# A change to a kernel

A Trainium2 kernel in raw Bass. Each change is traced through the code before it is run; then its result is given, and at the end why.

## The inputs

The reference program's inputs, by name, type and shape:

~~~text
r_dense: float32 [512, 128]
ids: int32 [512, 26]
tbl_0: float32 [12500, 128]
tbl_1: float32 [125000, 128]
tbl_2: float32 [1250, 128]
tbl_3: float32 [12500, 128]
tbl_4: float32 [1000, 128]
tbl_5: float32 [1000, 128]
tbl_6: float32 [1000, 128]
tbl_7: float32 [12500, 128]
tbl_8: float32 [12500, 128]
tbl_9: float32 [1250, 128]
tbl_10: float32 [12500, 128]
tbl_11: float32 [1250, 128]
tbl_12: float32 [1000, 128]
tbl_13: float32 [1250, 128]
tbl_14: float32 [1250, 128]
tbl_15: float32 [1250, 128]
tbl_16: float32 [1000, 128]
tbl_17: float32 [12500, 128]
tbl_18: float32 [1250, 128]
tbl_19: float32 [12500, 128]
tbl_20: float32 [12500, 128]
tbl_21: float32 [1250, 128]
tbl_22: float32 [1250, 128]
tbl_23: float32 [1000, 128]
tbl_24: float32 [1250, 128]
tbl_25: float32 [1250, 128]
W_top1: float32 [479, 512]
b_top1: float32 [512]
W_top2: float32 [512, 256]
b_top2: float32 [256]
W_top3: float32 [256, 1]
~~~

## The kernel

This version passes the check below.

~~~python
from contextlib import ExitStack
import concourse.bass as bass
from concourse import mybir
P = 128
BATCH = 512
TILES = BATCH // P
D = 128
SIZES = [12500, 125000, 1250, 12500, 1000, 1000, 1000, 12500, 12500, 1250, 12500, 1250, 1000, 1250, 1250, 1250, 1000,
         12500, 1250, 12500, 12500, 1250, 1250, 1000, 1250, 1250]
FIELDS = len(SIZES)
PLACES = FIELDS + 1
PAD = 32
SAMPLES = 4
H1 = 512
H2 = 256
ONEHOT = [4, 5, 6, 12, 16, 23, 2, 9, 11, 13, 14, 15]
K_OH = len(ONEHOT)
OH_ROWS = P
OH_CHUNKS = [-(-SIZES[f] // OH_ROWS) for f in ONEHOT]
KINDS = sorted(set(OH_CHUNKS))
TWO = 2
PAIRS = K_OH // TWO
UNITS = 2 * PAIRS
UNIT_CHUNKS = [OH_CHUNKS[TWO * (n // 2)] // 2 for n in range(UNITS)]
assert all(OH_CHUNKS[TWO * p] == OH_CHUNKS[TWO * p + 1] and OH_CHUNKS[TWO * p] % 2 == 0 for p in range(PAIRS))
MOST = max(UNIT_CHUNKS)
TABLES = 3
IDS = 2
HEADED = 2
HEAD = 2
PARTS = 3
HOTS = 4
GRAMS_FIRST = {40: 1, 42: 2, 45: 3, 47: 4, 52: 5}
LAYER1_FIRST = {49: 1, 50: 2}
LAYER2_FIRST = {54: 1}
ACT_EVERY = 5
DENSE_AFTER = 5
COPIED_AFTER = 8
ROWS_AFTER = {3: [(0, 0), (0, 1)], 5: [(0, 2), (0, 3)], 7: [(1, 0)], 8: [(1, 1)], 9: [(1, 2)], 10: [(1, 3)], 11: [(2, 0)]}
GATHERED = [f for f in range(FIELDS) if f not in ONEHOT]
PLACE_FIELDS = ONEHOT + GATHERED
FIRST = 1 + K_OH
ROW_TILES = TILES
LOOKUP_BANKS = 6
GROUPS = [(a, min(4, PLACES - a)) for a in range(FIRST, PLACES, 4)]
CHUNKS = 3
QUADS = P // PAD
LOW = FIELDS - QUADS * CHUNKS
SMALL = LOW - QUADS * CHUNKS
HIGH_ROWS = [LOW + CHUNKS * (g + 1) for g in range(QUADS)]
LOW_ROWS = [LOW - CHUNKS * g for g in range(QUADS)]
LOW_AT = [PAD - n for n in LOW_ROWS]
SMALL_AT = [PAD * (QUADS - SMALL + n) + HIGH_ROWS[QUADS - SMALL + n] for n in range(SMALL)]
MOVES = QUADS + SMALL
SHARED_MOVES = 3
PIECES = H2 // P
BLOCKS = H1 // P
BIAS_AT = PAD + HIGH_ROWS[1]
HALVES = 2
COUPLE = 2
COUPLED = PAD + FIELDS
GRAM_BANKS = 4
BANK = 512
QH = P // SAMPLES // HALVES
ACT_SAMPLES = 2
WARM_UP = 24
LOW_PARTS = {(n, 3): (n + 1, 0, UNIT_CHUNKS[n + 1]) for n in range(1, UNITS - 1)}
LOW_PARTS.update({(0, 0): (0, 0, HEAD), (0, 2): (0, HEAD, UNIT_CHUNKS[0]), (0, 3): (1, 0, HEAD),
                  (1, 1): (1, HEAD, UNIT_CHUNKS[1])})
def timeline():
    steps = []
    for i in range(UNITS):
        steps.append(("onehot", 0, i))
        steps += [("rows", t, g) for t, g in ROWS_AFTER.get(i, [])]
    steps += [("gram", 0, 0), ("gram", 0, 1), ("dense", 0, 0), ("rows", 2, 1), ("gram", 1, 0), ("rows", 2, 2),
              ("rows", 2, 3), ("gram", 1, 1), ("layer1", 0, 0), ("layer1", 0, 1), ("gram", 2, 0), ("layer2", 0, 0),
              ("gram", 2, 1), ("dense", 1, 0), ("layer1", 1, 0), ("layer1", 1, 1),
              ("rows", 3, 0), ("rows", 3, 1), ("dense", 2, 0), ("rows", 3, 2), ("rows", 3, 3),
              ("layer1", 2, 0), ("layer1", 2, 1), ("gram", 3, 0), ("gram", 3, 1), ("layer2", 1, 0), ("layer2", 2, 0),
              ("dense", 3, 0), ("layer1", 3, 0), ("layer2", 3, 0), ("turn", 0, 0), ("layer3", 3, 0)]
    return steps
STEPS = timeline()
def banks_filled(step):
    return sum(kind == "rows" for kind, _, _ in STEPS[:STEPS.index(step) + 1])
def first_hot(n):
    return sum(UNIT_CHUNKS[:n])
def split_parts(i, c):
    return i + min(i, HEADED) + (1 if i >= HEADED or c < HEAD else 2)
def by_both(t, u):
    return t == TILES - 1 and u % 2 == 1
def units_ready(t, u):
    if by_both(t, u):
        return u // 2 + 1
    return t + 1 + (u // 2 if t == TILES - 1 else 0)
def by_scalar(k):
    return k % ACT_EVERY == ACT_EVERY - 1
def hots_made(k, scalar):
    return sum(by_scalar(x) == scalar for x in range(k + 1))
def dlrm_tower(nc, dense, ids, ids_oh, tbls, small, w1, w2, tail, ends, out):
    f32, f32r, i32 = mybir.dt.float32, mybir.dt.float32r, mybir.dt.int32
    ALU, ACT = mybir.AluOpType, mybir.ActivationFunctionType
    with ExitStack() as ctx:
        def sb(name, shape, dt=f32):
            return ctx.enter_context(nc.sbuf_tensor(name, shape, dt))
        def pb(name, shape):
            return ctx.enter_context(nc.psum_tensor(name, shape, f32))
        def sem(name):
            return ctx.enter_context(nc.semaphore(name))
        idx = sb("idx", [P, TILES, len(GATHERED)], i32)
        dense_t = sb("dense_t", [D, BATCH])
        rows = sb("rows", [P, ROW_TILES, len(GATHERED), D])
        XT = sb("XT", [P, BATCH, PAD])
        Zt = sb("Zt", [P, TILES, CHUNKS, P])
        Zlow = sb("Zlow", [LOW, 2, LOW, P])
        w1_sb = sb("w1_sb", [P, CHUNKS + 1, H1])
        w2_sb = sb("w2_sb", [P, BLOCKS, H2])
        tail_sb = sb("tail_sb", [P, 2, PIECES])
        ident = sb("ident", [P, P])
        h2 = sb("h2", [P, PIECES, P])
        ends_sb = sb("ends_sb", [P, 2, H2])
        h2_sum_sb = sb("h2_sum_sb", [P, H2])
        y_column = sb("y_column", [P, TILES - 1])
        y = sb("y", [1, P])
        y_rows = sb("y_rows", [TILES - 1, P])
        ids_bc = sb("ids_bc", [OH_ROWS, IDS, TWO * BATCH], i32)
        rownum_i = sb("rownum_i", [OH_ROWS, len(KINDS), max(KINDS)], i32)
        rownum = sb("rownum", [OH_ROWS, len(KINDS), max(KINDS)])
        minus_row = sb("minus_row", [OH_ROWS, len(KINDS), max(KINDS)])
        table = sb("table", [OH_ROWS, TABLES, MOST * TWO * D])
        t_hi = sb("t_hi", [OH_ROWS, PARTS, MOST * TWO * D], f32r)
        t_lo = sb("t_lo", [OH_ROWS, PARTS, MOST * TWO * D], f32r)
        hot = sb("hot", [OH_ROWS, HOTS, TWO * BATCH], f32r)
        apart = sb("apart", [OH_ROWS, TWO * BATCH])
        h1 = apart[:].rearrange("p (t u b) -> p t u b", t=2, b=P)
        tp = pb("tp", [P, 2, BATCH])
        work = pb("work", [P, LOOKUP_BANKS, BANK])
        gr = work[:, 0:GRAM_BANKS, :].rearrange("p (h k) (q n) -> p h (k q) n", h=HALVES, n=COUPLE * PAD)
        l2 = work[:, GRAM_BANKS, :]
        l1 = work[:, GRAM_BANKS + 1, :].rearrange("p (u b) -> p u b", b=P)
        idx_in, dense_in, w1_in, w2_in = sem("idx_in"), sem("dense_in"), sem("w1_in"), sem("w2_in")
        ids_in = [sem(f"ids_in{i}") for i in range(PAIRS)]
        tail_in = [sem(f"tail_in{i}") for i in range(HEADED)]
        table_in = [sem(f"table_in{i}") for i in range(UNITS)]
        rows_in = [[sem(f"rows_in{t}_{g}") for g in range(len(GROUPS))] for t in range(TILES)]
        low_in = [sem(f"low_in{t}") for t in range(TILES)]
        tail_in_last, ends_in = sem("tail_in_last"), sem("ends_in")
        low_in_pool, y_out = sem("low_in_pool"), sem("y_out")
        ident_zero, ident_ready, xt_ready, zt_ready = (
            sem("ident_zero"), sem("ident_ready"), sem("xt_ready"), sem("zt_ready"))
        iota_ready, rownum_ready = sem("iota_ready"), sem("rownum_ready")
        hi_ready, lo_ready, apart_ready = sem("hi_ready"), sem("lo_ready"), sem("apart_ready")
        hot_dve, hot_act, hot_used = sem("hot_dve"), sem("hot_act"), sem("hot_used")
        lookup_copied, last_copied, dense_copied = sem("lookup_copied"), sem("last_copied"), sem("dense_copied")
        tp_full, tp_empty = sem("tp_full"), sem("tp_empty")
        gram_full, gram_dve, gram_act = sem("gram_full"), sem("gram_dve"), sem("gram_act")
        low_dve, low_act = sem("low_dve"), sem("low_act")
        l1_part, l1_full, h1_ready, l2_full = sem("l1_part"), sem("l1_full"), sem("h1_ready"), sem("l2_full")
        h1_act, h2_act = sem("h1_act"), sem("h2_act")
        h2_sum, h2_ready, l3_full, y_ready = sem("h2_sum"), sem("h2_ready"), sem("l3_full"), sem("y_ready")
        turn_full, rows_ready, last_ready = sem("turn_full"), sem("rows_ready"), sem("last_ready")
        def lookup_bank(i):
            return work[:, i % LOOKUP_BANKS, :]
        def l1_block(t, u):
            if t < TILES - 1:
                return l1[:, u, :]
            if u < COUPLE:
                return tp[:, u, 0:P]
            return work[:, u - COUPLE, 0:P]
        def l2_block(t, v):
            if t < TILES - 1:
                return l2[:, 0:H2] if t < TILES - 2 else work[:, GRAM_BANKS + 1, 0:H2]
            return work[:, GRAM_BANKS - 1 - v, 0:P]
        l3 = tp[0:1, 0, P:2 * P]
        y_turned = tp[0:TILES - 1, 1, P:2 * P]
        block = ctx.enter_context(nc.Block())
        def low_stars(queue, t, quadrants, moved):
            queue.wait_ge(low_dve, HALVES * (t + 1))
            queue.wait_ge(low_act, HALVES * (t + 1))
            queue.wait_ge(zt_ready, 1)
            for g in quadrants:
                n = LOW_ROWS[g]
                queue.dma_start(Zt[PAD * g + LOW_AT[g]:PAD * (g + 1), t, :, :].rearrange("n c b -> n (c b)"),
                                Zlow[0:n, t % 2, n - CHUNKS:n, :].rearrange("n c b -> n (c b)")).then_inc(moved, 16)
        def low_smalls(queue, t):
            queue.wait_ge(low_dve, HALVES * (t + 1))
            queue.wait_ge(low_act, HALVES * (t + 1))
            queue.wait_ge(zt_ready, 1)
            for n, at in enumerate(SMALL_AT):
                queue.dma_start(Zt[at:at + 1, t, n:SMALL, :],
                                Zlow[n:n + 1, t % 2, n:SMALL, :]).then_inc(low_in[t], 16)
        @block.sync
        def _(sp):
            def pair_ids(p):
                if p >= IDS:
                    sp.wait_ge(hot_used, first_hot(2 * (p - IDS + 1)))
                sp.dma_start(ids_bc[:, p % IDS, :],
                             ids_oh[p:p + 1, :].broadcast_to((OH_ROWS, TWO * BATCH))).then_inc(ids_in[p], 16)
            sp.dma_start(idx[:], ids.rearrange("p (t f) -> p t f", t=TILES)).then_inc(idx_in, 16)
            pair_ids(0)
            for i in range(UNITS):
                n = UNIT_CHUNKS[i]
                if i >= TABLES:
                    sp.wait_ge(lo_ready, split_parts(i - TABLES, MOST))
                for part, (c0, c1) in enumerate([(0, HEAD), (HEAD, n)] if i < HEADED else [(0, n)]):
                    if i == 0 and part == 0:
                        continue
                    sp.dma_start(table[:, i % TABLES, c0 * TWO * D:c1 * TWO * D],
                                 small[i][:, c0 * TWO * D:c1 * TWO * D]).then_inc(table_in[i] if part == 0 else tail_in[i], 16)
                if i > 0 and i % 2 == 0:
                    pair_ids(i // 2)
                if i == DENSE_AFTER:
                    sp.dma_start(dense_t[:], dense).then_inc(dense_in, 16)
            sp.dma_start(w1_sb[:], w1).then_inc(w1_in, 16)
            sp.dma_start(w2_sb[:], w2.rearrange("(j p) k -> p j k", p=P)).then_inc(w2_in, 16)
            sp.dma_start(tail_sb[:], tail).then_inc(tail_in_last, 16)
            sp.dma_start(ends_sb[:], ends.broadcast_to((P, 2 * H2)).rearrange("p (e k) -> p e k", e=2)).then_inc(ends_in, 16)
            for t in range(TILES):
                low_stars(sp, t, range(QUADS - (SHARED_MOVES if t == TILES - 1 else 0)), low_in[t])
                low_smalls(sp, t)
            sp.wait_ge(rows_ready, 1)
            sp.dma_start(out[0:(TILES - 1) * P, :].rearrange("(t p) o -> t (p o)", t=TILES - 1), y_rows[:]).then_inc(y_out, 16)
            sp.wait_ge(last_ready, 1)
            sp.dma_start(out[(TILES - 1) * P:BATCH, :].rearrange("p o -> o p"), y[:]).then_inc(y_out, 16)
            sp.wait_ge(y_out, 16 * 2)
        @block.gpsimd
        def _(pool):
            nc.gpsimd.memset(ident[:], 0.0).then_inc(ident_zero, 1)
            for v, n in enumerate(KINDS):
                nc.gpsimd.iota(rownum_i[:, v, :], pattern=[[1, max(KINDS)]], base=0,
                               channel_multiplier=n).then_inc(iota_ready, 1)
            pool.wait_ge(ident_zero, 1)
            nc.gpsimd.affine_select(out=ident[:], in_=ident[:], compare_op=ALU.not_equal, fill=1.0, base=0,
                                    pattern=[[-1, P]], channel_multiplier=1).then_inc(ident_ready, 1)
            nc.gpsimd.memset(Zt[:], 1.0).then_inc(zt_ready, 1)
            def row_turn(j):
                if j in GRAMS_FIRST:
                    pool.wait_ge(gram_full, GRAMS_FIRST[j])
                if j in LAYER1_FIRST:
                    pool.wait_ge(l1_part, LAYER1_FIRST[j])
                if j in LAYER2_FIRST:
                    pool.wait_ge(l2_full, LAYER2_FIRST[j])
            pool.wait_ge(idx_in, 16)
            for t in range(TILES):
                for g, (a, n) in enumerate(GROUPS):
                    for place in range(a, a + n):
                        f = PLACE_FIELDS[place - 1]
                        row_turn(t * len(GATHERED) + place - FIRST)
                        nc.gpsimd.indirect_dma_start(
                            rows[:, t, place - FIRST, :], None, tbls[f],
                            bass.IndirectOffsetOnAxis(ap=idx[:, t, place - FIRST:place - FIRST + 1], axis=0)).then_inc(rows_in[t][g], 16)
            low_stars(nc.gpsimd, TILES - 1, range(QUADS - SHARED_MOVES, QUADS), low_in_pool)
        @block.tensor
        def _(pe):
            banks, halves = 0, 0
            def from_dense(t, u):
                nc.tensor.matmul(l1_block(t, u), w1_sb[:, CHUNKS, u * P:(u + 1) * P], dense_t[:, t * P:(t + 1) * P],
                                 start=t == TILES - 1 or u == 0, stop=False)
            def from_pairs(t, u):
                for c in range(CHUNKS):
                    last = nc.tensor.matmul(l1_block(t, u), w1_sb[:, c, u * P:(u + 1) * P],
                                            Zt[:, t, c, :], start=False,
                                            stop=c == CHUNKS - 1 and (t == TILES - 1 or u == BLOCKS - 1))
                return last
            pe.wait_ge(ident_ready, 1)
            for _ in range(WARM_UP):
                nc.tensor.transpose(l1[:, 0, :], ident[:], ident[:])
            for kind, t, i in STEPS:
                tile = slice(t * P, (t + 1) * P)
                bank = banks % 2
                if kind == "rows":
                    if banks >= 2:
                        pe.wait_ge(tp_empty, banks - 1)
                    banks += 1
                if kind == "rows":
                    a, n = GROUPS[i]
                    pe.wait_ge(rows_in[t][i], 16 * n)
                    for j in range(n):
                        last = nc.tensor.transpose(tp[:, bank, j * P:(j + 1) * P],
                                                   rows[:, t, a + j - FIRST, :], ident[:])
                    last.then_inc(tp_full, 1)
                elif kind == "onehot":
                    pair, half = divmod(i, 2)
                    if half == 0 and TWO * (pair + 1) > LOOKUP_BANKS:
                        pe.wait_ge(lookup_copied, pair + 1 - LOOKUP_BANKS // TWO)
                    for c in range(UNIT_CHUNKS[i]):
                        k = first_hot(i) + c
                        if c == 0 or (i < HEADED and c == HEAD):
                            pe.wait_ge(hi_ready, split_parts(i, c))
                            pe.wait_ge(lo_ready, split_parts(i, c))
                        pe.wait_ge(hot_act if by_scalar(k) else hot_dve, hots_made(k, by_scalar(k)))
                        for e in range(TWO):
                            columns = slice((c * TWO + e) * D, (c * TWO + e + 1) * D)
                            bank = lookup_bank(TWO * pair + e)
                            one = hot[:, k % HOTS, e * BATCH:(e + 1) * BATCH]
                            nc.tensor.matmul(bank, t_hi[:, i % PARTS, columns], one,
                                             start=half == 0 and c == 0, stop=False)
                            last = nc.tensor.matmul(bank, t_lo[:, i % PARTS, columns], one,
                                                    start=False, stop=half == 1 and c == UNIT_CHUNKS[i] - 1)
                        last.then_inc(hot_used, 1)
                elif kind == "gram":
                    pe.wait_ge(tp_empty, banks_filled(("rows", t, len(GROUPS) - 1)))
                    if halves == 0:
                        pe.wait_ge(lookup_copied, PAIRS - 1)
                        pe.wait_ge(last_copied, 1)
                        pe.wait_ge(dense_copied, 1)
                        pe.wait_ge(xt_ready, 1)
                    if halves >= HALVES:
                        pe.wait_ge(gram_dve, halves - HALVES + 1)
                        pe.wait_ge(gram_act, halves - HALVES + 1)
                    for q in range(QH):
                        for s in range(0, SAMPLES, COUPLE):
                            b = t * P + (i * SAMPLES + s) * QH + COUPLE * q
                            last = nc.tensor.matmul(gr[PAD * s:PAD * s + COUPLED, halves % HALVES, q, 0:COUPLE * FIELDS],
                                                    XT[:, b:b + COUPLE, :].rearrange("d s n -> d (s n)")[:, 0:COUPLED],
                                                    XT[:, b:b + COUPLE, 1:PLACES], start=True, stop=True)
                    last.then_inc(gram_full, 1)
                    halves += 1
                elif kind == "dense":
                    if t == 0:
                        pe.wait_ge(lookup_copied, PAIRS)
                        pe.wait_ge(w1_in, 16)
                        pe.wait_ge(dense_in, 16)
                    elif t < TILES - 1:
                        pe.wait_ge(h1_ready, t)
                    else:
                        pe.wait_ge(gram_dve, HALVES * TILES - 1)
                        pe.wait_ge(gram_act, HALVES * TILES - 1)
                        pe.wait_ge(tp_empty, banks)
                    for u in range(BLOCKS):
                        from_dense(t, u)
                elif kind == "layer1" and t == TILES - 1:
                    pe.wait_ge(gram_dve, HALVES * TILES)
                    pe.wait_ge(gram_act, HALVES * TILES)
                    pe.wait_ge(low_in[t], 16 * (MOVES - SHARED_MOVES))
                    pe.wait_ge(low_in_pool, 16 * SHARED_MOVES)
                    for u in range(BLOCKS):
                        from_pairs(t, u).then_inc(l1_full, 1)
                elif kind == "layer1":
                    if i == 0:
                        pe.wait_ge(gram_dve, HALVES * (t + 1))
                        pe.wait_ge(gram_act, HALVES * (t + 1))
                        pe.wait_ge(low_in[t], 16 * MOVES)
                    for u in range(i * BLOCKS // 2, (i + 1) * BLOCKS // 2):
                        last = from_pairs(t, u)
                    last.then_inc(l1_part, 1)
                elif kind == "layer2" and t < TILES - 1:
                    if t == 0:
                        pe.wait_ge(w2_in, 16)
                    elif t == 1:
                        pe.wait_ge(y_ready, 1)
                    pe.wait_ge(h1_ready, t + 1)
                    for u in range(BLOCKS):
                        last = nc.tensor.matmul(l2_block(t, 0), h1[:, t % 2, u, :], w2_sb[:, u, :], start=u == 0,
                                                stop=u == BLOCKS - 1)
                    last.then_inc(l2_full, 1)
                elif kind == "layer2":
                    for v in range(PIECES):
                        for u in range(BLOCKS):
                            if by_both(t, u):
                                pe.wait_ge(h1_act, units_ready(t, u))
                            else:
                                pe.wait_ge(h1_ready, units_ready(t, u))
                            last = nc.tensor.matmul(l2_block(t, v), w2_sb[:, u, v * P:(v + 1) * P],
                                                    h1[:, t % 2, u, :], start=u == 0, stop=u == BLOCKS - 1)
                        last.then_inc(l2_full, 1)
                elif kind == "layer3":
                    for v in range(PIECES):
                        if v == 0:
                            pe.wait_ge(h2_ready, 1)
                        else:
                            pe.wait_ge(h2_act, 1)
                        last = nc.tensor.matmul(l3, tail_sb[:, 1, v:v + 1], h2[:, v, :], start=v == 0,
                                                stop=v == PIECES - 1)
                    last.then_inc(l3_full, 1)
                elif kind == "turn":
                    pe.wait_ge(y_ready, TILES - 1)
                    nc.tensor.transpose(y_turned, y_column[:], ident[:]).then_inc(turn_full, 1)
        def column(s):
            return s % COUPLE * FIELDS
        def copy_low(copy, t, h, half, s):
            first = h * SAMPLES * QH + s // COUPLE * COUPLE * QH + s % COUPLE
            end = first + COUPLE * QH - 1
            return copy(Zlow[:, t % 2, :, first:end:COUPLE],
                        gr[PAD * s:PAD * s + LOW, half, :, column(s):column(s) + LOW].rearrange("n q m -> n m q"))
        def copy_high(copy, t, h, half, s):
            first = h * SAMPLES * QH + s // COUPLE * COUPLE * QH + s % COUPLE
            end = first + COUPLE * QH - 1
            for g, n in enumerate(HIGH_ROWS):
                last = copy(Zt[PAD * g:PAD * g + n, t, :, first:end:COUPLE],
                            gr[PAD * s:PAD * s + n, half, :, column(s) + n - CHUNKS:column(s) + n].rearrange("n q c -> n c q"))
            return last
        @block.scalar
        def _(act):
            banks, halves = 0, 0
            def high_part(i, c0, c1):
                act.wait_ge(tail_in[i] if i < HEADED and c0 else table_in[i], 16)
                if i >= PARTS:
                    act.wait_ge(hot_used, first_hot(i - PARTS + 1))
                nc.scalar.copy(t_hi[:, i % PARTS, c0 * TWO * D:c1 * TWO * D],
                               table[:, i % TABLES, c0 * TWO * D:c1 * TWO * D]).then_inc(hi_ready, 1)
            mine = [k for k in range(first_hot(UNITS)) if by_scalar(k)]
            def mine_in(i):
                return [j for j, k in enumerate(mine) if first_hot(i) <= k < first_hot(i + 1)]
            def distance(i, j):
                act.wait_ge(ids_in[i // 2], 16)
                act.wait_ge(rownum_ready, 2)
                if j > 0:
                    act.wait_ge(hot_act, j)
                c = i % 2 * UNIT_CHUNKS[i] + mine[j] - first_hot(i)
                nc.scalar.activation(apart[:], ids_bc[:, i // 2 % IDS, :], ACT.Abs,
                                     bias=minus_row[:, KINDS.index(2 * UNIT_CHUNKS[i]), c:c + 1]).then_inc(apart_ready, 1)
            def one_hot(j):
                k = mine[j]
                act.wait_ge(apart_ready, j + 1)
                if k >= HOTS:
                    act.wait_ge(hot_used, k - HOTS + 1)
                nc.scalar.activation(hot[:, k % HOTS, :], apart[:], ACT.Relu, bias=1.0,
                                     scale=-1.0).then_inc(hot_act, 1)
            def copy_lookups(p):
                act.wait_ge(hot_used, first_hot(2 * (p + 1)))
                first = TWO * p % LOOKUP_BANKS
                found = work[:, first:first + TWO, :].rearrange("p n b -> p b n")
                at = slice(1 + TWO * p, 1 + TWO * (p + 1))
                if p == PAIRS - 1:
                    nc.scalar.copy(XT[:, 0:P, at], found[:, 0:P, :]).then_inc(last_copied, 1)
                    nc.scalar.copy(XT[:, P:BATCH, at], found[:, P:BATCH, :]).then_inc(lookup_copied, 1)
                else:
                    nc.scalar.copy(XT[:, :, at], found).then_inc(lookup_copied, 1)
            nc.scalar.dma_start(table[:, 0, 0:HEAD * TWO * D], small[0][:, 0:HEAD * TWO * D]).then_inc(table_in[0], 16)
            high_part(0, 0, HEAD)
            high_part(0, HEAD, UNIT_CHUNKS[0])
            distance(1, 0)
            high_part(1, 0, HEAD)
            high_part(1, HEAD, UNIT_CHUNKS[1])
            for kind, t, i in STEPS:
                if kind == "onehot":
                    if i == 0:
                        one_hot(0)
                        high_part(2, 0, UNIT_CHUNKS[2])
                        continue
                    coming = mine_in(i + 1) if i + 1 < UNITS else []
                    for j in coming:
                        distance(i + 1, j)
                    early = [j for j in coming if mine[j] < first_hot(i + 1) + 2]
                    for j in early:
                        one_hot(j)
                    if i + 2 < UNITS:
                        high_part(i + 2, 0, UNIT_CHUNKS[i + 2])
                    for j in coming:
                        if j not in early:
                            one_hot(j)
                    if i % 2 == 0:
                        copy_lookups(i // 2 - 1)
                    if i == UNITS - 1:
                        copy_lookups(PAIRS - 1)
                elif kind == "gram":
                    if halves == 0:
                        act.wait_ge(zt_ready, 1)
                    if i == 0 and t >= 2:
                        act.wait_ge(low_in[t - 2], 16 * MOVES)
                    act.wait_ge(gram_full, halves + 1)
                    first, second = range(SAMPLES - ACT_SAMPLES, SAMPLES)
                    copy_low(nc.scalar.copy, t, i, halves % HALVES, first)
                    copy_low(nc.scalar.copy, t, i, halves % HALVES, second).then_inc(low_act, 1)
                    if i == 1:
                        copy_high(nc.scalar.copy, t, 0, (halves - 1) % HALVES, second).then_inc(gram_act, 1)
                    copy_high(nc.scalar.copy, t, i, halves % HALVES, first)
                    if i == 1:
                        copy_high(nc.scalar.copy, t, i, halves % HALVES, second).then_inc(gram_act, 1)
                    halves += 1
                elif kind == "rows":
                    act.wait_ge(tp_full, banks_filled((kind, t, i)))
                    a, n = GROUPS[i]
                    nc.scalar.copy(
                        XT[:, t * P:(t + 1) * P, a:a + n],
                        tp[:, banks % 2, 0:n * P].rearrange("p (n b) -> p b n", n=n)).then_inc(tp_empty, 1)
                    banks += 1
                elif kind == "layer1" and t == TILES - 1:
                    act.wait_ge(l2_full, t - 1)
                    for u in range(1, BLOCKS, 2):
                        act.wait_ge(l1_full, 1 + u)
                        nc.scalar.activation(h1[:, t % 2, u, :], l1_block(t, u), ACT.Relu).then_inc(h1_act, 1)
                elif kind == "layer2" and t == TILES - 1:
                    act.wait_ge(tail_in_last, 16)
                    act.wait_ge(l2_full, t + PIECES)
                    nc.scalar.activation(h2[:, 1, :], l2_block(t, 1), ACT.Relu,
                                         bias=tail_sb[:, 0, 1:2]).then_inc(h2_act, 1)
        @block.vector
        def _(dve):
            halves = 0
            nc.vector.memset(XT[:, :, PLACES:PAD], 0.0).then_inc(xt_ready, 1)
            dve.wait_ge(iota_ready, len(KINDS))
            nc.vector.tensor_copy(rownum[:], rownum_i[:]).then_inc(rownum_ready, 1)
            nc.vector.tensor_scalar(minus_row[:], rownum_i[:], -1.0, None, ALU.mult).then_inc(rownum_ready, 1)
            dve.wait_ge(rownum_ready, 2)
            def low_part(i, c0, c1):
                dve.wait_ge(hi_ready, split_parts(i, c0))
                if i >= PARTS:
                    dve.wait_ge(hot_used, first_hot(i - PARTS + 1))
                columns = slice(c0 * TWO * D, c1 * TWO * D)
                nc.vector.tensor_tensor(t_lo[:, i % PARTS, columns], table[:, i % TABLES, columns],
                                        t_hi[:, i % PARTS, columns].bitcast(f32), ALU.subtract).then_inc(lo_ready, 1)
            def end_tile(t):
                if t == 0:
                    dve.wait_ge(ends_in, 16)
                else:
                    dve.wait_ge(y_ready, t)
                dve.wait_ge(l2_full, t + 1)
                nc.vector.tensor_tensor(h2_sum_sb[:], l2_block(t, 0), ends_sb[:, 0, :], ALU.add).then_inc(h2_sum, 1)
                dve.wait_ge(h2_sum, t + 1)
                nc.vector.scalar_tensor_tensor(out=h2_sum_sb[:], in0=h2_sum_sb[:], scalar=0.0, in1=ends_sb[:, 1, :],
                                               op0=ALU.max, op1=ALU.mult,
                                               accum_out=y_column[:, t:t + 1]).then_inc(y_ready, 1)
            low_part(*LOW_PARTS[0, 0])
            for kind, t, i in STEPS:
                if kind == "onehot":
                    dve.wait_ge(ids_in[i // 2], 16)
                    for c in range(UNIT_CHUNKS[i]):
                        if (i, c) in LOW_PARTS and i + c:
                            low_part(*LOW_PARTS[i, c])
                        k = first_hot(i) + c
                        if not by_scalar(k):
                            if k >= HOTS:
                                dve.wait_ge(hot_used, k - HOTS + 1)
                            v, at = KINDS.index(2 * UNIT_CHUNKS[i]), i % 2 * UNIT_CHUNKS[i] + c
                            nc.vector.tensor_scalar(hot[:, k % HOTS, :], ids_bc[:, i // 2 % IDS, :],
                                                    rownum[:, v, at:at + 1], None,
                                                    ALU.is_equal).then_inc(hot_dve, 1)
                    if i == COPIED_AFTER:
                        dve.wait_ge(dense_in, 16)
                        nc.vector.tensor_copy(XT[:, :, 0], dense_t[:]).then_inc(dense_copied, 1)
                elif kind == "gram":
                    if halves == 0:
                        dve.wait_ge(zt_ready, 1)
                    if i == 0 and t >= 2:
                        dve.wait_ge(low_in[t - 2], 16 * MOVES)
                    dve.wait_ge(gram_full, halves + 1)
                    first, second = range(SAMPLES - ACT_SAMPLES)
                    copy_low(nc.vector.tensor_copy, t, i, halves % HALVES, first)
                    copy_low(nc.vector.tensor_copy, t, i, halves % HALVES, second).then_inc(low_dve, 1)
                    if i == 1:
                        copy_high(nc.vector.tensor_copy, t, 0, (halves - 1) % HALVES, second).then_inc(gram_dve, 1)
                    copy_high(nc.vector.tensor_copy, t, i, halves % HALVES, first)
                    if i == 1:
                        copy_high(nc.vector.tensor_copy, t, i, halves % HALVES, second).then_inc(gram_dve, 1)
                    halves += 1
                elif kind == "layer1" and i == (1 if t < TILES - 1 else 0):
                    if t >= 2:
                        dve.wait_ge(l2_full, t - 1)
                    if t < TILES - 1:
                        dve.wait_ge(l1_part, 2 * (t + 1))
                        nc.vector.tensor_scalar(h1[:, t % 2, :, :], l1[:], 0.0, None, ALU.max).then_inc(h1_ready, 1)
                    else:
                        for u in range(0, BLOCKS, 2):
                            dve.wait_ge(l1_full, 1 + u)
                            nc.vector.tensor_scalar(h1[:, t % 2, u, :], l1_block(t, u), 0.0, None,
                                                    ALU.max).then_inc(h1_ready, 1)
                            if u == 0:
                                end_tile(TILES - 2)
                elif kind == "layer2" and t < TILES - 2:
                    end_tile(t)
                elif kind == "layer2" and t == TILES - 1:
                    dve.wait_ge(tail_in_last, 16)
                    dve.wait_ge(l2_full, t + 1)
                    nc.vector.tensor_scalar(h2[:, 0, :], l2_block(t, 0), tail_sb[:, 0, 0:1], 0.0,
                                            ALU.add, ALU.max).then_inc(h2_ready, 1)
                elif kind == "layer3":
                    dve.wait_ge(l3_full, 1)
                    nc.vector.tensor_copy(y[:], l3).then_inc(last_ready, 1)
                elif kind == "turn":
                    dve.wait_ge(turn_full, 1)
                    nc.vector.tensor_copy(y_rows[:], y_turned).then_inc(rows_ready, 1)
def kernel(**inputs):
    import numpy as np
    import concourse.bacc as bacc
    from concourse import mybir as mb
    from concourse.bass_utils import run_bass_kernel_spmd as run
    nc = bacc.Bacc("TRN2", target_bir_lowering=False, num_devices=1)
    place_of = {0: 0, **{f + 1: 1 + i for i, f in enumerate(PLACE_FIELDS)}}
    top1 = np.asarray(inputs["W_top1"])
    w1 = np.zeros((P, CHUNKS + 1, H1), top1.dtype)
    pairs = [sorted((place_of[n], place_of[m])) for n in range(PLACES) for m in range(n + 1, PLACES)]
    for row, (n, m) in enumerate(pairs):
        if m > LOW:
            g, c = divmod(m - LOW - 1, CHUNKS)
            w1[PAD * g + n, c] = top1[row]
        elif m > SMALL:
            g, c = divmod(m - SMALL - 1, CHUNKS)
            g = QUADS - 1 - g
            w1[PAD * g + LOW_AT[g] + n, c] = top1[row]
        else:
            w1[SMALL_AT[n], m - 1] = top1[row]
    w1[BIAS_AT, CHUNKS - 1] = np.asarray(inputs["b_top1"])
    w1[:, CHUNKS] = top1[len(pairs):]
    ids = np.asarray(inputs["ids"])
    arrays = {"dense": np.asarray(inputs["r_dense"]).T, "ids": ids[:, GATHERED].reshape(TILES, P, -1).transpose(1, 0, 2).reshape(P, -1), "ids_oh": ids[:, ONEHOT].T.reshape(PAIRS, TWO * BATCH), "w1": w1, "w2": inputs["W_top2"],
              "tail": np.stack([np.asarray(inputs["b_top2"]).reshape(PIECES, P).T,
                                np.asarray(inputs["W_top3"]).reshape(PIECES, P).T], axis=1),
              "ends": np.concatenate([np.asarray(inputs["b_top2"]).reshape(1, H2),
                                      np.asarray(inputs["W_top3"]).reshape(1, H2)], axis=1)}
    arrays.update({f"tbl_{f}": inputs[f"tbl_{f}"] for f in GATHERED})
    padded = []
    for i, f in enumerate(ONEHOT):
        whole = np.zeros((OH_ROWS * OH_CHUNKS[i], D), np.asarray(inputs[f"tbl_{f}"]).dtype)
        whole[:SIZES[f]] = np.asarray(inputs[f"tbl_{f}"])
        padded.append(whole.reshape(OH_ROWS, OH_CHUNKS[i], D))
    for n, chunks in enumerate(UNIT_CHUNKS):
        pair, half = divmod(n, 2)
        arrays[f"small_{n}"] = np.stack([padded[TWO * pair + e][:, half * chunks:(half + 1) * chunks]
                                         for e in range(TWO)], axis=2).reshape(OH_ROWS, chunks * TWO * D)
    arrays = {n: np.ascontiguousarray(a) for n, a in arrays.items()}
    aps = {n: nc.dram_tensor(n, a.shape, mb.dt.from_np(a.dtype), kind="ExternalInput").ap() for n, a in arrays.items()}
    out = nc.dram_tensor("y_out_dram", (BATCH, 1), mb.dt.float32, kind="ExternalOutput").ap()
    dlrm_tower(nc, aps["dense"], aps["ids"], aps["ids_oh"], {f: aps[f"tbl_{f}"] for f in GATHERED},
               [aps[f"small_{n}"] for n in range(UNITS)], aps["w1"], aps["w2"], aps["tail"], aps["ends"], out)
    r = run(nc, [arrays], core_ids=[0])
    return r.results[0]["y_out_dram"]
~~~

## The check

Each version is built for the chip and then run in the instruction-level simulator with its race detector on. The run must end, and the outputs must be finite and agree with the reference within bounds. A version can fail by a data race, a semaphore race, a deadlock, NaN or inf, wrong values, a read of memory that it has not written, or a refusal by the build. The simulator fills memory that was never written with NaN and refuses most reads of bytes that still belong to an earlier tile. The race detector takes semaphore waits and drains, with what follows from them, as order. Queue order serves between TensorE's matmuls and transposes, except in the row-tile case below; on another engine it does not order a compute instruction's write after an earlier compute instruction's read, whatever the distance. It also counts as data races, when nothing orders them, two engines on one PSUM bank and 32-partition quadrant, reads included; two matmuls from different row tiles of one tiling mode into one bank and quadrant; and two Pool instructions in which different Q7 cores both read or both write the same 16 partitions, the cores being counted from each operand's start partition. A wait on an engine's compute instruction covers its earlier compute instructions. Most reads of SBUF or PSUM bytes last written under another tensor's name are refused, padding included.

## Change 1, to the kernel above

~~~diff
--- before.py
+++ after.py
@@ -36,6 +36,7 @@
 ACT_EVERY = 5
 DENSE_AFTER = 5
 COPIED_AFTER = 8
+PADDED_AFTER = 4
 ROWS_AFTER = {3: [(0, 0), (0, 1)], 5: [(0, 2), (0, 3)], 7: [(1, 0)], 8: [(1, 1)], 9: [(1, 2)], 10: [(1, 3)], 11: [(2, 0)]}
 GATHERED = [f for f in range(FIELDS) if f not in ONEHOT]
 PLACE_FIELDS = ONEHOT + GATHERED
@@ -63,7 +64,10 @@
 BANK = 512
 QH = P // SAMPLES // HALVES
 ACT_SAMPLES = 2
-WARM_UP = 24
+WARM_UP = 9
+WARM_AFTER = 4
+SPREAD_BANK = 3
+XT_HALF = BATCH // 2
 LOW_PARTS = {(n, 3): (n + 1, 0, UNIT_CHUNKS[n + 1]) for n in range(1, UNITS - 1)}
 LOW_PARTS.update({(0, 0): (0, 0, HEAD), (0, 2): (0, HEAD, UNIT_CHUNKS[0]), (0, 3): (1, 0, HEAD),
                   (1, 1): (1, HEAD, UNIT_CHUNKS[1])})
@@ -130,6 +134,9 @@
         t_hi = sb("t_hi", [OH_ROWS, PARTS, MOST * TWO * D], f32r)
         t_lo = sb("t_lo", [OH_ROWS, PARTS, MOST * TWO * D], f32r)
         hot = sb("hot", [OH_ROWS, HOTS, TWO * BATCH], f32r)
+        ids_row = ids_bc[0:1, 1, :]
+        ids_line = hot[0:1, HOTS - 1, :]
+        ones = hot[0:1, HOTS - 2, 0:P]
         apart = sb("apart", [OH_ROWS, TWO * BATCH])
         h1 = apart[:].rearrange("p (t u b) -> p t u b", t=2, b=P)
         tp = pb("tp", [P, 2, BATCH])
@@ -138,7 +145,7 @@
         l2 = work[:, GRAM_BANKS, :]
         l1 = work[:, GRAM_BANKS + 1, :].rearrange("p (u b) -> p u b", b=P)
         idx_in, dense_in, w1_in, w2_in = sem("idx_in"), sem("dense_in"), sem("w1_in"), sem("w2_in")
-        ids_in = [sem(f"ids_in{i}") for i in range(PAIRS)]
+        ids_in = {i: sem(f"ids_in{i}") for i in range(1, PAIRS)}
         tail_in = [sem(f"tail_in{i}") for i in range(HEADED)]
         table_in = [sem(f"table_in{i}") for i in range(UNITS)]
         rows_in = [[sem(f"rows_in{t}_{g}") for g in range(len(GROUPS))] for t in range(TILES)]
@@ -147,6 +154,8 @@
         low_in_pool, y_out = sem("low_in_pool"), sem("y_out")
         ident_zero, ident_ready, xt_ready, zt_ready = (
             sem("ident_zero"), sem("ident_ready"), sem("xt_ready"), sem("zt_ready"))
+        ids_row_in, ones_ready, line_ready = sem("ids_row_in"), sem("ones_ready"), sem("line_ready")
+        spread, spread_again, first_copied, first_half = sem("spread"), sem("spread_again"), sem("first_copied"), sem("first_half")
         iota_ready, rownum_ready = sem("iota_ready"), sem("rownum_ready")
         hi_ready, lo_ready, apart_ready = sem("hi_ready"), sem("lo_ready"), sem("apart_ready")
         hot_dve, hot_act, hot_used = sem("hot_dve"), sem("hot_act"), sem("hot_used")
@@ -170,6 +179,7 @@
             if t < TILES - 1:
                 return l2[:, 0:H2] if t < TILES - 2 else work[:, GRAM_BANKS + 1, 0:H2]
             return work[:, GRAM_BANKS - 1 - v, 0:P]
+        ids_spread = work[:, SPREAD_BANK:SPREAD_BANK + TWO, :]
         l3 = tp[0:1, 0, P:2 * P]
         y_turned = tp[0:TILES - 1, 1, P:2 * P]
         block = ctx.enter_context(nc.Block())
@@ -191,12 +201,14 @@
         @block.sync
         def _(sp):
             def pair_ids(p):
-                if p >= IDS:
+                if p == 1:
+                    sp.wait_ge(line_ready, TWO)
+                else:
                     sp.wait_ge(hot_used, first_hot(2 * (p - IDS + 1)))
                 sp.dma_start(ids_bc[:, p % IDS, :],
                              ids_oh[p:p + 1, :].broadcast_to((OH_ROWS, TWO * BATCH))).then_inc(ids_in[p], 16)
+            sp.dma_start(ids_row, ids_oh[0:1, :]).then_inc(ids_row_in, 16)
             sp.dma_start(idx[:], ids.rearrange("p (t f) -> p t f", t=TILES)).then_inc(idx_in, 16)
-            pair_ids(0)
             for i in range(UNITS):
                 n = UNIT_CHUNKS[i]
                 if i >= TABLES:
@@ -264,6 +276,14 @@
             pe.wait_ge(ident_ready, 1)
             for _ in range(WARM_UP):
                 nc.tensor.transpose(l1[:, 0, :], ident[:], ident[:])
+            pe.wait_ge(ones_ready, 1)
+            for home, done in ((ids_spread, spread), (tp, spread_again)):
+                for e in range(TWO):
+                    pe.wait_ge(line_ready, e + 1)
+                    nc.tensor.matmul(home[:, e, :], ones, ids_line[:, e * BATCH:(e + 1) * BATCH],
+                                     start=True, stop=True).then_inc(done, 1)
+            for _ in range(WARM_AFTER):
+                nc.tensor.transpose(l1[:, 0, :], ident[:], ident[:])
             for kind, t, i in STEPS:
                 tile = slice(t * P, (t + 1) * P)
                 bank = banks % 2
@@ -284,16 +304,23 @@
                         pe.wait_ge(lookup_copied, pair + 1 - LOOKUP_BANKS // TWO)
                     for c in range(UNIT_CHUNKS[i]):
                         k = first_hot(i) + c
-                        if c == 0 or (i < HEADED and c == HEAD):
+                        new_part = c == 0 or (i < HEADED and c == HEAD)
+                        if new_part:
                             pe.wait_ge(hi_ready, split_parts(i, c))
-                            pe.wait_ge(lo_ready, split_parts(i, c))
-                        pe.wait_ge(hot_act if by_scalar(k) else hot_dve, hots_made(k, by_scalar(k)))
+                        if k == 0:
+                            pe.wait_ge(first_half, 1)
+                        else:
+                            pe.wait_ge(hot_act if by_scalar(k) else hot_dve, hots_made(k, by_scalar(k)))
                         for e in range(TWO):
+                            if k == 0 and e == 1:
+                                pe.wait_ge(hot_dve, 1)
                             columns = slice((c * TWO + e) * D, (c * TWO + e + 1) * D)
                             bank = lookup_bank(TWO * pair + e)
                             one = hot[:, k % HOTS, e * BATCH:(e + 1) * BATCH]
                             nc.tensor.matmul(bank, t_hi[:, i % PARTS, columns], one,
                                              start=half == 0 and c == 0, stop=False)
+                            if new_part and e == 0:
+                                pe.wait_ge(lo_ready, split_parts(i, c))
                             last = nc.tensor.matmul(bank, t_lo[:, i % PARTS, columns], one,
                                                     start=False, stop=half == 1 and c == UNIT_CHUNKS[i] - 1)
                         last.then_inc(hot_used, 1)
@@ -303,7 +330,7 @@
                         pe.wait_ge(lookup_copied, PAIRS - 1)
                         pe.wait_ge(last_copied, 1)
                         pe.wait_ge(dense_copied, 1)
-                        pe.wait_ge(xt_ready, 1)
+                        pe.wait_ge(xt_ready, 2)
                     if halves >= HALVES:
                         pe.wait_ge(gram_dve, halves - HALVES + 1)
                         pe.wait_ge(gram_act, halves - HALVES + 1)
@@ -402,7 +429,10 @@
             def mine_in(i):
                 return [j for j, k in enumerate(mine) if first_hot(i) <= k < first_hot(i + 1)]
             def distance(i, j):
-                act.wait_ge(ids_in[i // 2], 16)
+                if i // 2 == 0:
+                    act.wait_ge(first_copied, TWO)
+                else:
+                    act.wait_ge(ids_in[i // 2], 16)
                 act.wait_ge(rownum_ready, 2)
                 if j > 0:
                     act.wait_ge(hot_act, j)
@@ -428,6 +458,9 @@
                     nc.scalar.copy(XT[:, :, at], found).then_inc(lookup_copied, 1)
             nc.scalar.dma_start(table[:, 0, 0:HEAD * TWO * D], small[0][:, 0:HEAD * TWO * D]).then_inc(table_in[0], 16)
             high_part(0, 0, HEAD)
+            for e in range(TWO):
+                act.wait_ge(spread_again, e + 1)
+                nc.scalar.copy(ids_bc[:, 0, e * BATCH:(e + 1) * BATCH], tp[:, e, :]).then_inc(first_copied, 1)
             high_part(0, HEAD, UNIT_CHUNKS[0])
             distance(1, 0)
             high_part(1, 0, HEAD)
@@ -488,11 +521,20 @@
         @block.vector
         def _(dve):
             halves = 0
-            nc.vector.memset(XT[:, :, PLACES:PAD], 0.0).then_inc(xt_ready, 1)
+            nc.vector.memset(ones.bitcast(f32), 1.0).then_inc(ones_ready, 1)
             dve.wait_ge(iota_ready, len(KINDS))
             nc.vector.tensor_copy(rownum[:], rownum_i[:]).then_inc(rownum_ready, 1)
             nc.vector.tensor_scalar(minus_row[:], rownum_i[:], -1.0, None, ALU.mult).then_inc(rownum_ready, 1)
+            nc.vector.memset(XT[:, 0:XT_HALF, PLACES:PAD], 0.0).then_inc(xt_ready, 1)
+            dve.wait_ge(ids_row_in, 16)
+            for e in range(TWO):
+                nc.vector.tensor_copy(ids_line[:, e * BATCH:(e + 1) * BATCH],
+                                      ids_row[:, e * BATCH:(e + 1) * BATCH]).then_inc(line_ready, 1)
             dve.wait_ge(rownum_ready, 2)
+            def first_compare(e):
+                dve.wait_ge(spread, e + 1)
+                return nc.vector.tensor_scalar(hot[:, 0, e * BATCH:(e + 1) * BATCH], ids_spread[:, e, :],
+                                               rownum[:, KINDS.index(2 * UNIT_CHUNKS[0]), 0:1], None, ALU.is_equal)
             def low_part(i, c0, c1):
                 dve.wait_ge(hi_ready, split_parts(i, c0))
                 if i >= PARTS:
@@ -511,21 +553,28 @@
                 nc.vector.scalar_tensor_tensor(out=h2_sum_sb[:], in0=h2_sum_sb[:], scalar=0.0, in1=ends_sb[:, 1, :],
                                                op0=ALU.max, op1=ALU.mult,
                                                accum_out=y_column[:, t:t + 1]).then_inc(y_ready, 1)
+            first_compare(0).then_inc(first_half, 1)
             low_part(*LOW_PARTS[0, 0])
+            first_compare(1).then_inc(hot_dve, 1)
             for kind, t, i in STEPS:
                 if kind == "onehot":
-                    dve.wait_ge(ids_in[i // 2], 16)
+                    if i // 2 == 0:
+                        dve.wait_ge(first_copied, TWO)
+                    else:
+                        dve.wait_ge(ids_in[i // 2], 16)
                     for c in range(UNIT_CHUNKS[i]):
                         if (i, c) in LOW_PARTS and i + c:
                             low_part(*LOW_PARTS[i, c])
                         k = first_hot(i) + c
-                        if not by_scalar(k):
+                        if not by_scalar(k) and k > 0:
                             if k >= HOTS:
                                 dve.wait_ge(hot_used, k - HOTS + 1)
                             v, at = KINDS.index(2 * UNIT_CHUNKS[i]), i % 2 * UNIT_CHUNKS[i] + c
                             nc.vector.tensor_scalar(hot[:, k % HOTS, :], ids_bc[:, i // 2 % IDS, :],
                                                     rownum[:, v, at:at + 1], None,
                                                     ALU.is_equal).then_inc(hot_dve, 1)
+                    if i == PADDED_AFTER:
+                        nc.vector.memset(XT[:, XT_HALF:BATCH, PLACES:PAD], 0.0).then_inc(xt_ready, 1)
                     if i == COPIED_AFTER:
                         dve.wait_ge(dense_in, 16)
                         nc.vector.tensor_copy(XT[:, :, 0], dense_t[:]).then_inc(dense_copied, 1)
~~~

### Trace

1. The diff, hunk by hunk.
 - Constants: PADDED_AFTER=4, WARM_UP 24→9, WARM_AFTER=4, SPREAD_BANK=3, XT_HALF=256.
 - Views: `ids_row` is partition 0 of `ids_bc` slot 1, `ids_line` is partition 0 of `hot` slot 3, and `ones` is 128 columns of partition 0 of `hot` slot 2.
 - Semaphores: `ids_in` loses key 0. New ones are ids_row_in, ones_ready, line_ready, spread, spread_again, first_copied and first_half.
 - `ids_spread` is work banks 3 and 4.
 - SP: one-row load, `pair_ids(0)` removed, `pair_ids(1)` waits on line_ready.
 - PE: four K=1 matmuls into banks 3, 4 and both tp banks, then four transposes into bank 5. The k=0 waits are split, the lo_ready wait moves, and xt_ready is awaited at 2.
 - ACT: two copies tp→`ids_bc` slot 0, and `distance` waits on first_copied.
 - DVE: memset of `ones`, split XT memset, ids_line copies, `first_compare`, k=0 removed from the loop.

2. Sizes. Fields of 1000 rows give 8 chunks and fields of 1250 give 10, so UNIT_CHUNKS is 4 six times, then 5 six times. The first scalar hot is k=4, in unit 1. first_hot(2)=8. SBUF does not grow, because the new names are views. PSUM stays at 2+6 banks.

3. Is `ids_row` written before it is read, and kept long enough? `sp.dma_start(ids_row, ids_oh[0:1, :])` raises ids_row_in by 16, and DVE waits 16. `pair_ids(1)`, at i=2, overwrites slot 1 after `sp.wait_ge(line_ready, TWO)`, which is both DVE copies complete. The overwrite is ordered.

4. Who writes `ones` and `ids_line` before PE reads? The DVE memset raises ones_ready and PE waits 1. Each ids_line half raises line_ready. PE waits 1, then 2, and the second home repeats satisfied waits. All increments come from DVE alone, so no other source can meet these waits.

5. Can a one-hot overwrite those operands while matmuls still read them? k=2 writes slot 2 and k=3 writes slot 3, both with no hot_used wait since k<4. Before unit 0's loop, however, DVE executes `dve.wait_ge(first_copied, TWO)`. ACT's second copy waited on spread_again 2, which is the last of the four matmuls, and the Trainium skill's TensorE page says matmuls complete in program order. All reads of both slots are therefore finished. k=1 uses slot 1 and k=0 uses slot 0, disjoint from the views.

6. Does the first comparison meet a PSUM conflict? DVE reads bank 3 after spread 1 while PE may write bank 4 and then the tp banks. It reads bank 4 after spread 2 while PE may write tp, bank 5 or, at k=0, e=0, bank 0. ACT reads tp bank 0 after spread_again 1 while PE writes tp bank 1. No bank is shared at once. WARM_AFTER goes to `l1[:, 0, :]`, bank 5, untouched by the readers.

7. Are banks 3 and 4 free when lookups reach them? Pair 0 writes banks 0 and 1, pair 1 writes 2 and 3, pair 2 writes 4 and 5. At k=0, e=1, PE waits hot_dve 1, raised by `first_compare(1)`, which also covers `first_compare(0)`. Unit 2's write to bank 3 comes later in the PE queue. Each such bank begins with start=True at half 0, c 0, so neither the ids nor the warm-up values stay in the sums.

8. tp has no wait for the first two `rows` steps: `if banks >= 2`. Could the transposes of rows (0,0), after unit 3, overwrite what ACT is reading? Between the ACT copies and that step, PE waits hi_ready 2 at unit 0, c=2. ACT raises the second hi_ready in `high_part(0, HEAD, ...)`, issued after both copies, so that wait covers them.

9. First trip of PE at k=0: hi_ready 1, first_half 1, then t_hi into bank 0. Then comes `if new_part and e == 0: pe.wait_ge(lo_ready, ...)`, value 1, then t_lo. e=1 follows after hot_dve 1. At k=1 hots_made gives 2, and the DVE loop's first hot raises hot_dve to 2. The removed k=0 increment is replaced exactly once. Middle trip, unit 0, c=2: hi_ready 2, then lo_ready 2 before the first t_lo. Last unit 11, c=0: split_parts(11,0)=11+2+1=14, with lo_ready still awaited before any t_lo of that unit. No t_lo read escapes.

10. Could the waits form a cycle? DVE needs iota, ids_row_in, spread 1, hi_ready 1, spread 2 and first_copied 2. ACT makes hi_ready 1 before waiting on spread_again. PE needs only ident_ready, ones_ready and line_ready before all four matmuls, and DVE raises the latter two before its first spread wait. SP's wait for line_ready sits behind the ids_row load and tables 0 to 2. No edge returns.

11. Slot 0 of `ids_bc`: ACT writes both halves. `distance(1, 0)` waits first_copied 2 on its own queue, and DVE waits it too. `pair_ids(2)` waits hot_used 8. This follows DVE's compares through k=7, and also ACT's `one_hot(0)` for k=4, which comes after its distance. Thus both readers have finished. Key 0 of `ids_in` is referenced nowhere: distance and DVE branch on i//2==0, and the loop calls pair_ids only for 1 to 5.

12. Are the values exact? Pair 0 holds fields 4 and 5, with ids up to 999, ten bits. A product with 1.0 over one partition is one term. The Trainium skill does not state float32r's mantissa width. The kernel's high/low split implies it is reduced, but ten bits is small. ACT converts integral fp32 to i32. `first_compare` uses `KINDS.index(8)`, row 0, the same entry that i=0, c=0 used, after rownum_ready 2.

13. Operand legality. The matmuls take [1,128] and [1,512] of one f32r tensor into [128,512], one full bank each, as the Trainium skill's PSUM page allows. All start at partition 0, so there is only one row tile. `tensor_scalar` has a single PSUM tensor input and the ACT copy writes SBUF. `ones.bitcast(f32)` in the memset writes exactly representable 1.0 through an f32 view. Whether the builder demands an f32r-typed producer for an f32r matmul operand is not shown by the printed lines, so this remains the residual doubt.

14. XT padding: samples 0-255 are zeroed early and 256-511 after unit 4, both from DVE, and the gram step awaits xt_ready 2. Columns 27-31 are disjoint from ACT's lookup and row copies. The second memset is issued well before dense_copied, so no wait is left starving.

15. Weighing: no unordered pair, unwritten read or cycle was found. The riskiest new access is ACT's read of tp against the unguarded first row transposes, closed by `pe.wait_ge(hi_ready, split_parts(i, c))` at c=HEAD. The reuse of hot slots 2 and 3 is closed by `dve.wait_ge(first_copied, TWO)`. The forecast is a pass, with a small remaining chance of a build refusal over the f32-typed memset feeding an f32r matmul.

Verdict before the run: it passes the check (chance of passing: 85 in 100).

### Result

The version passed the check. It also gave the right result on a Trainium2 chip.

## Why change 1 passed

A near version failed with a data race:

~~~text
PsumBankConflict: PSUM bank conflict (core 0): Activation READ(work) and the earlier DVE READ(work) both use PSUM bank 5, partitions 0-31, and nothing orders them: the earlier instruction is DVE instruction #7 and engine Activation is only synchronized with DVE instructions through #5.
[cut]
~~~

From that version to this one:

~~~diff
--- before.py
+++ after.py
@@ -156,5 +156,5 @@
             sem("ident_zero"), sem("ident_ready"), sem("xt_ready"), sem("zt_ready"))
         ids_row_in, ones_ready, line_ready = sem("ids_row_in"), sem("ones_ready"), sem("line_ready")
-        spread, first_copied, first_half = sem("spread"), sem("first_copied"), sem("first_half")
+        spread, spread_again, first_copied, first_half = sem("spread"), sem("spread_again"), sem("first_copied"), sem("first_half")
         iota_ready, rownum_ready = sem("iota_ready"), sem("rownum_ready")
         hi_ready, lo_ready, apart_ready = sem("hi_ready"), sem("lo_ready"), sem("apart_ready")
@@ -278,8 +278,9 @@
                 nc.tensor.transpose(l1[:, 0, :], ident[:], ident[:])
             pe.wait_ge(ones_ready, 1)
-            for e in range(TWO):
-                pe.wait_ge(line_ready, e + 1)
-                nc.tensor.matmul(ids_spread[:, e, :], ones, ids_line[:, e * BATCH:(e + 1) * BATCH],
-                                 start=True, stop=True).then_inc(spread, 1)
+            for home, done in ((ids_spread, spread), (tp, spread_again)):
+                for e in range(TWO):
+                    pe.wait_ge(line_ready, e + 1)
+                    nc.tensor.matmul(home[:, e, :], ones, ids_line[:, e * BATCH:(e + 1) * BATCH],
+                                     start=True, stop=True).then_inc(done, 1)
             for _ in range(WARM_AFTER):
                 nc.tensor.transpose(l1[:, 0, :], ident[:], ident[:])
@@ -459,6 +460,6 @@
             high_part(0, 0, HEAD)
             for e in range(TWO):
-                act.wait_ge(spread, e + 1)
-                nc.scalar.copy(ids_bc[:, 0, e * BATCH:(e + 1) * BATCH], ids_spread[:, e, :]).then_inc(first_copied, 1)
+                act.wait_ge(spread_again, e + 1)
+                nc.scalar.copy(ids_bc[:, 0, e * BATCH:(e + 1) * BATCH], tp[:, e, :]).then_inc(first_copied, 1)
             high_part(0, HEAD, UNIT_CHUNKS[0])
             distance(1, 0)
~~~

The easiest break was two engines reading one spread bank. The ids reach PSUM once for DVE's `first_compare` and are needed again for ACT's copy into `ids_bc` slot 0. The line that keeps this right is `for home, done in ((ids_spread, spread), (tp, spread_again)):`. DVE reads only work banks 3 and 4, and ACT reads only `tp[:, e, :]`.

The near version made one copy. ACT waited `act.wait_ge(spread, e + 1)` and read `ids_spread[:, e, :]`, while DVE's first comparison waited on the same increment and read the same bank. Both waits depend only on PE, so nothing orders the two reads. The tp tensor takes two banks, so work bank 3 is the message's PSUM bank 5. Counted from one, DVE's #5 is the first `ids_line` copy, which PE awaited, and #7 is `first_compare(0)`. That matches "only synchronized with DVE instructions through #5".

The deciding rule is the check's and the PSUM page's: two engines may not use one bank and quadrant unordered, reads included. The page reports ScalarE and VectorE reads colliding on trn2. This near version on a chip is not run.

Later tp reuse is closed too: PE's wait for hi_ready 2 at unit 0, c=HEAD follows both ACT copies and precedes the first row transposes.

The trace in hindsight. The forecast was right. Step 6 decided it: it gives DVE banks 3 and 4, ACT the tp banks, and says "No bank is shared at once". Step 15 ranked the tp reuse as riskiest rather than the split of readers that the near run shows failing; that ranking is weaker, though the closing line it quotes holds. Step 13 left open whether the builder refuses the f32 memset feeding an f32r matmul; the pass settles that it does not. Step 12's conversion and float32r precision rested partly on inference, and the check and the chip's right result settle them for these ids.

To carry over. When a matmul result in PSUM gains readers on two engines, check that the reads are ordered with each other or use separate banks or 32-partition quadrants; waiting on the same matmul orders neither reader against the other.
